# A change to a kernel

A Trainium2 kernel in raw Bass. Each change is traced through the code before it is run; then its result is given, and at the end why.

## The inputs

From the reference program:

~~~python
kernel_name = 'mk_early_fusion_embed_d2_tok_img768_r4_c01d93'
~~~

The reference program's inputs, by name, type and shape:

~~~text
x: float32 [16, 3, 112, 112]
x_txt: int32 [16, 77]
mask_BS_i1_0: int32 [16, 77]
L0_tok_W: float32 [192, 3840]
L0_tok_b: float32 [192]
L0_tok_gamma: float32 [192]
L0_tok_beta: float32 [192]
L0_txt_word_emb: float32 [30522, 192]
L0_txt_pos_emb: float32 [128, 192]
L0_txt_type_emb: float32 [2, 192]
L0_txt_ln_gamma: float32 [192]
L0_txt_ln_beta: float32 [192]
L0_attn_proj: float32 [64, 16]
L0_attn_ln1_g: float32 [192]
L0_attn_ln1_b: float32 [192]
L0_attn_ln2_g: float32 [192]
L0_attn_ln2_b: float32 [192]
L0_attn_W1: float32 [192, 768]
L0_attn_b1: float32 [768]
L0_attn_W2: float32 [768, 192]
L0_attn_b2: float32 [192]
L0_ffn_enc_w: float32 [192, 64]
L0_ffn_enc_b: float32 [64]
L0_ffn_sw_w: float32 [64, 8]
L0_ffn_sw_b: float32 [8]
L0_ffn_w1: float32 [8, 192, 64]
L0_ffn_b1: float32 [8, 64]
L0_ffn_w2: float32 [8, 64, 192]
L0_ffn_b2: float32 [8, 192]
L1_attn_W_q: float32 [192, 192]
L1_attn_W_k: float32 [192, 192]
L1_attn_W_v: float32 [192, 192]
L1_attn_W_o: float32 [192, 192]
L1_ffn_frac: float32 [2, 256]
L1_ffn_Wq: float32 [192, 192]
L1_ffn_bq: float32 [192]
L1_ffn_Wk: float32 [192, 192]
L1_ffn_bk: float32 [192]
L1_ffn_Wv: float32 [192, 192]
L1_ffn_bv: float32 [192]
L1_ffn_Wo: float32 [192, 192]
L1_ffn_bo: float32 [192]
L1_ffn_gamma: float32 []
L1_ffn_ln1_g: float32 [192]
L1_ffn_ln1_b: float32 [192]
L1_ffn_ln2_g: float32 [192]
L1_ffn_ln2_b: float32 [192]
L1_ffn_Wg: float32 [4, 192]
L1_ffn_bg: float32 [4]
L1_ffn_W1: float32 [4, 192, 768]
L1_ffn_b1: float32 [4, 768]
L1_ffn_W2: float32 [4, 768, 192]
L1_ffn_b2: float32 [4, 192]
~~~

## The kernel

This version passes the check below. Parts that the changes do not touch are left out, as marked.

~~~python
from contextlib import ExitStack
import concourse.bass as bass
from concourse import mybir
F32 = mybir.dt.float32
BF16 = mybir.dt.bfloat16
I32 = mybir.dt.int32
ALU = mybir.AluOpType
ACT = mybir.ActivationFunctionType
AX = mybir.AxisListType
B = 16
TI = 49
TW = 64 + 55
TT = 77
T = TI + TT
D = 192
KC = 96
NK = D // KC
HEADS = 12
HD = D // HEADS
HPC = KC // HD
M = 64
F = 768
FC = F // 128
G = 4
GT = G * T
NG = B // G
E0 = 8
R0 = 64
UNITS = 4
C0 = E0 * R0 // 128
E1 = 4
PF = 6
P1B = 4
(V_TOKB, V_TOKG, V_TOKBETA, V_TXTG, V_TXTB, V_L1G, V_L1B, V_L2G, V_L2B, V_FB2,
 V_N1G, V_N1B, V_N2G, V_N2B) = range(14)
def program(nc, p1, tokw, ids, types, word_emb, pos_emb, type_emb, vecs, favor_bd, f_w1, f_b1, f_w2,
            enc_w, sw_w, x_w1, x_b1, x_w2, x_b2, a_w, g_w, gate_w, m_w1, m_b1, m_w2, m_b2, gamma,
            rope, ident_in, causal_in, headmask_in, expand_in, iota_in, out):
    with ExitStack() as ctx:
        def sb(name, shape, dt=F32):
            return ctx.enter_context(nc.sbuf_tensor(name, shape, dt))
        def sem(name):
            return ctx.enter_context(nc.semaphore(name))
        bank = ctx.enter_context(nc.psum_tensor("bank", [128, 8, 512], F32))
        stream = sb("stream", [T, B, D])
        x1 = sb("x1", [T, B, D])
        vec = sb("vec", [T, 14, D])
        ident = sb("ident", [128, 128])
# ... lines 49 to 56 left out
        xs = sb("xs", [T, G, D])
        xt = sb("xt", [KC + 1, 2, NK, T])
        ot = sb("ot", [KC + 1, 2, NK, T])
        xtg = sb("xtg", [KC + 1, NK, GT])
# ... lines 61 to 63 left out
        gabs = sb("gabs", [T, 1])
        gneg = sb("gneg", [T, 1])
        w_bd = sb("w_bd", [KC, HPC * M])
        w_f1 = sb("w_f1", [KC, NK, F])
        w_fb1 = sb("w_fb1", [128, FC])
        w_f2 = sb("w_f2", [128, FC, D])
        w_enc = sb("w_enc", [KC + 1, NK, R0])
# ... lines 71 to 74 left out
        w_xb2 = sb("w_xb2", [E0, D])
        w_a = sb("w_a", [KC, NK, 4 * D])
        w_g = sb("w_g", [KC + 1, NK, 4 * D])
        w_gate = sb("w_gate", [KC + 1, NK, E1])
        w_mb1 = sb("w_mb1", [128, E1, FC])
        w_mb2 = sb("w_mb2", [E1, D])
        w_m1 = sb("w_m1", [KC, E1, NK, F])
        w_m2 = sb("w_m2", [128, E1, FC, D])
        work = sb("work", [128, PF * 5 * D])
        tokw_sb = work[:].rearrange("p (c s d) -> p c s d", c=PF, s=5)
# ... lines 85 to 88 left out
        pos = sb("pos", [TT, D])
        hid = work[:, 0:FC * GT].rearrange("p (f t) -> p f t", f=FC)
        acc = work[0:T, FC * GT:FC * GT + G * D].rearrange("p (t d) -> p t d", t=G)
        st = sb("st", [T, B, 6])
        mean = sb("mean", [T, B])
        rstd = sb("rstd", [T, B])
        var = sb("var", [T, B])
# ... lines 96 to 110 left out
        at = sb("at", [T, 2, D])
# ... lines 112 to 127 left out
        lg = sb("lg", [T, G, E0])
        pe_ = sb("pe_", [T, G, E0])
# ... lines 130 to 134 left out
        oht = sb("oht", [E0, GT])
# ... lines 136 to 139 left out
        def S(name):
            if name not in sems:
                sems[name] = sem(name)
            return sems[name]
        early = [(pos[:], pos_emb), (vec[:], vecs.partition_broadcast(T))]
        weights = [(ident[:], ident_in[0]), (w_bd[:], favor_bd), (w_f1[:], f_w1), (w_fb1[:], f_b1),
                   (w_f2[:], f_w2), (w_enc[:], enc_w), (w_sw[:], sw_w), (w_x1[:], x_w1), (w_xb1[:], x_b1),
                   (w_x2[:], x_w2), (w_xb2[:], x_b2), (iota8[:], iota_in), (w_a[:], a_w), (ropes[:], rope),
                   (headmask[:], headmask_in), (w_g[:], g_w), (gamma_sb[:], gamma.partition_broadcast(T)),
                   (w_gate[:], gate_w), (w_mb1[:], m_b1), (w_mb2[:], m_b2)]
        late = [(w_m1[:], m_w1), (w_m2[:], m_w2)]
        NW = len(weights)
        block = ctx.enter_context(nc.Block())
# ... lines 153 to 159 left out
        def _(sp):
            sp.dma_start(ids_sb[:], ids).then_inc(S("ids_in"), 16)
            sp.dma_start(types_sb[:], types).then_inc(S("ids_in"), 16)
            sp.dma_start(tokw_sb, tokw).then_inc(S("tokw_in"), 16)
            for u in range(P1B):
                sp.dma_start(p1_sb[:, u, :], p1[u]).then_inc(S(f"p1_in{u}"), 16)
                if u == 1:
                    for dst, src in early:
                        sp.dma_start(dst, src).then_inc(S("early_in"), 16)
            for k in range(P1B, B // 2):
                sp.wait_ge(S("tok_mm"), k - P1B + 1)
                sp.dma_start(p1_sb[:, k % P1B, :], p1[k]).then_inc(S(f"p1_in{k % P1B}"), 16)
            sp.wait_ge(S("txt_ready"), 1)
            sp.dma_start(stream[TI:T, :, :], txt[:]).then_inc(S("text_in"), 16)
            for h in range(2):
                place_images(sp, h, 0)
            for g in range(NG):
                sp.wait_ge(S("final"), G * g + G)
                sp.dma_start(out[G * g:G * g + G].rearrange("b t d -> t b d"), stream[:, G * g:G * g + G, :]).then_inc(S("out_done"), 16)
            sp.wait_ge(S("out_done"), 16 * NG)
        def group_loop(eng, front, slot, n):
            front(n, 0)
            with eng.Fori(0, NG - 1) as g:
                slot(g, True)
            slot(NG - 1, False)
        def inside(k):
            return not isinstance(k, int) or 0 <= k < B
        def attention_loop(eng, slot, enter=None, leave=None):
            for b in range(-3, 1):
                slot(b, b % 2)
            with eng.Fori(0, (B - 4) // 2) as i:
                if enter:
                    enter(i)
                for u in range(2):
                    slot(2 * i + (u + 1), (u + 1) % 2)
                if leave:
                    leave()
            for b in range(B - 3, B + 1):
                slot(b, b % 2)
# ... lines 199 to 247 left out
            def kernel_slot(b, u):
                if inside(b - 1):
                    pool.wait_ge(S("f_at"), b)
                    nc.gpsimd.tensor_tensor(x1[:, b - 1, :], x1[:, b - 1, :], at[:, 0, :], ALU.add).then_inc(S("f_x1sum"), 1)
                    pool.wait_ge(S("f_x1sum"), b)
                    nc.gpsimd.tensor_tensor(stream[:, b - 1, :], stream[:, b - 1, :], x1[:, b - 1, :], ALU.add).then_inc(S("f_sum"), 1)
                if inside(b + 2):
                    pool.wait_ge(S("f_xs"), b + 3)
                    nc.gpsimd.tensor_tensor(sq[:, u, :], xs[:, u, :], xs[:, u, :], ALU.mult).then_inc(S("f_sq"), 1)
                if inside(b + 1):
                    pool.wait_ge(S("f_ekexp"), b + 2)
                    nc.gpsimd.tensor_tensor(ek[:, 1 - u, :], ek[:, 1 - u, :], feps[0:T].to_broadcast([T, F]), ALU.add).then_inc(S("f_ek"), 1)
# ... lines 260 to 271 left out
        def _(dve):
            count = {"n": 0, "i": None, "per": 0, "c": 0}
            def enter(i, per):
                count.update(i=i, per=per, c=0)
            def leave(trips):
                assert count["c"] == count["per"], count
                count.update(n=count["n"] + trips * count["per"], i=None, c=0)
            def done(ins):
                ins.then_inc(S("dve_step"), 1)
                if count["i"] is None:
                    count["n"] += 1
                    dve.wait_ge(S("dve_step"), count["n"])
                else:
                    count["c"] += 1
                    dve.wait_ge(S("dve_step"), count["i"] * count["per"] + (count["n"] + count["c"]))
# ... lines 287 to 297 left out
            def count_row(P, src, b):
                nc.vector.bn_stats(st[0:P, b, :], src[0:P, b, :]).then_inc(S("stats"), 1)
# ... lines 300 to 311 left out
            def counted_norms():
                stats[0] += B
                dve.wait_ge(S("rstd_ready"), deviations(T, B, 1e-5))
            def normalise(dst, src, P, b):
                return nc.vector.tensor_scalar(dst, src, mean[0:P, bass.ts(b, 1)], rstd[0:P, bass.ts(b, 1)],
                                               ALU.subtract, ALU.mult)
# ... lines 318 to 331 left out
            def affine(x, P, n, g, b):
                done(nc.vector.tensor_tensor(x, x, vec[0:P, g, :].unsqueeze(1).to_broadcast([P, n, D]), ALU.mult))
                return nc.vector.tensor_tensor(x, x, vec[0:P, b, :].unsqueeze(1).to_broadcast([P, n, D]), ALU.add)
# ... lines 335 to 381 left out
            def per_head(x):
                return x.rearrange("p (k h) -> p k h", k=2).unsqueeze(3).to_broadcast([T, 2, HPC, M])
            feats = bank[0:T, 1:3, 0:HPC * M].rearrange("p k (h m) -> p k h m", m=M)
            def by_heads(x):
                return x.rearrange("p (k h m) -> p k h m", k=2, m=M)
# ... lines 387 to 425 left out
            dve.wait_ge(S("f_sum"), B)
            counted_norms()
            def group_tokens(n, g):
                if n == "x":
                    src, scale = stream, None
                else:
                    src, scale = x1, (V_L2G, V_L2B) if n == "n" else (V_N1G, V_N1B)
                for t in range(G):
                    ins = normalise(xs[:, t, :], src[:, 4 * g + t, :], T, 4 * g + t)
                if scale:
                    done(ins)
                    ins = affine(xs[:], T, G, *scale)
                ins.then_inc(S(n + "_xs"), 1)
            def gelu_slot(g, more):
                if more:
                    enter(g, 2 + 4)
                    dve.wait_ge(S("n_xtmm"), g + 1)
                    group_tokens("n", g + 1)
                for t in range(G):
                    b = 4 * g + t
                    dve.wait_ge(S("n_y"), b + 1)
                    done(nc.vector.tensor_tensor(at[:, t % 2, :], bank[0:T, 4 + t, 0:D], vec[:, V_FB2, :], ALU.add))
                    nc.vector.tensor_tensor(stream[:, b, :], stream[:, b, :], at[:, t % 2, :], ALU.add).then_inc(S("n_sum"), 1)
                    dve.wait_ge(S("n_sum"), b + 1)
                    count_row(T, stream, b)
                if more:
                    leave(NG - 1)
            group_loop(dve, group_tokens, gelu_slot, "n")
            def first_of(dst, values, top):
                n = values.shape[2]
                dve_top = gstat[:, top, :].unsqueeze(2).to_broadcast([T, G, n])
                done(nc.vector.tensor_reduce(gstat[:, top, :], values, AX.X, ALU.max))
                done(nc.vector.tensor_tensor(hit[:, :, 0:n], values, dve_top, ALU.is_ge))
                done(nc.vector.tensor_tensor(hit[:, :, 0:n], hit[:, :, 0:n], iota8[:, 0:n].unsqueeze(1).to_broadcast([T, G, n]), ALU.mult))
                done(nc.vector.tensor_reduce(gstat[:, 3, :], hit[:, :, 0:n], AX.X, ALU.min))
                return nc.vector.tensor_tensor(dst, hit[:, :, 0:n], gstat[:, 3, :].unsqueeze(2).to_broadcast([T, G, n]), ALU.is_equal)
            def softmax(n, logits, name, k):
                done(nc.vector.tensor_reduce(gstat[:, 0, :], logits, AX.X, ALU.max))
                nc.vector.tensor_tensor(lg[:, :, 0:n], logits, gstat[:, 0, :].unsqueeze(2).to_broadcast([T, G, n]),
                                        ALU.subtract).then_inc(S(name + "_lg"), 1)
                dve.wait_ge(S(name + "_exp"), k)
                done(nc.vector.tensor_reduce(gstat[:, 1, :], lg[:, :, 0:n], AX.X, ALU.add))
                done(nc.vector.reciprocal(gstat[:, 1, :], gstat[:, 1, :]))
                done(nc.vector.tensor_tensor(pe_[:, :, 0:n], lg[:, :, 0:n], gstat[:, 1, :].unsqueeze(2).to_broadcast([T, G, n]), ALU.mult))
# ... lines 470 to 530 left out
            def unit_scores(q):
                return bank[0:T, 4 + q, 0:3 * T].rearrange("p (h t) -> p h t", t=T)
            def unit_max(q):
                return nc.vector.tensor_reduce(smax[:, 3 * q:3 * q + 3], unit_scores(q), AX.X, ALU.max)
# ... lines 535 to 629 left out
            attention_loop(dve, standard_slot, lambda i: enter(i, 2 * (2 * 7 + 1)), lambda: leave((B - 4) // 2))
            dve.wait_ge(S("g_sum"), B)
            counted_norms()
            def expert_sums(g, e, start):
                for t in range(G):
                    dve.wait_ge(S("m_y"), 16 * g + (4 * e + t + 1))
                    if e == 2:
                        dve.wait_ge(S("m_bsum"), 4 * g + (t + 1))
                    elif e > 0:
                        dve.wait_ge(S("m_acc"), 16 * g + (4 * e + t - 3))
                    nc.vector.scalar_tensor_tensor(acc[:, t, :], bank[0:T, 4 + t, 0:D], pe_[:, t, E1 + e:E1 + e + 1],
                                                   start[:, t, :], ALU.mult, ALU.add).then_inc(S("m_acc"), 1)
            def mixture_slot(g, more):
                if more:
                    enter(g, 16 + 2 + 1 + 3 + 1 + 2)
                dve.wait_ge(S("m_logits"), g + 1)
                softmax(E1, bank[0:T, 1, 0:G * E1].rearrange("p (t e) -> p t e", e=E1), "m", g + 1)
                p4, o1, o2 = pe_[:, :, 0:E1], onehot[:, :, 0:E1], one2[:, :, 0:E1]
                done(first_of(o1, p4, 2))
                done(nc.vector.scalar_tensor_tensor(lg[:, :, 0:E1], o1, -2.0, p4, ALU.mult, ALU.add))
                done(first_of(o2, lg[:, :, 0:E1], 2))
                done(nc.vector.tensor_tensor(o1, o1, o2, ALU.add))
                nc.vector.tensor_tensor(pe_[:, :, E1:2 * E1], o1, p4, ALU.mult).then_inc(S("m_comb"), 1)
                dve.wait_ge(S("m_comb"), g + 1)
                expert_sums(g, 0, xs)
                dve.wait_ge(S("m_combt"), g + 1)
                nc.vector.tensor_copy(oht[0:E1, :], bank[0:E1, 0, 0:GT]).then_inc(S("m_combts"), 1)
                expert_sums(g, 1, acc)
                for t in range(G):
                    dve.wait_ge(S("m_acc"), 16 * g + (4 + t + 1))
                    nc.vector.tensor_tensor(acc[:, t, :], acc[:, t, :], bank[0:T, 4 + t, 256:256 + D], ALU.add).then_inc(S("m_bsum"), 1)
                if more:
                    group_tokens("m", g + 1)
                expert_sums(g, 2, acc)
                expert_sums(g, 3, acc)
                dve.wait_ge(S("m_acc"), 16 * g + 16)
                for t in range(G):
                    ins = nc.vector.bn_stats(st[:, t, :], acc[:, t, :])
                done(ins)
                moments(T, G, 1e-5, done).then_inc(S("m_var"), 1)
                dve.wait_ge(S("m_rstd"), g + 1)
                for t in range(G):
                    ins = nc.vector.tensor_scalar(acc[:, t, :], acc[:, t, :], mean[:, t:t + 1], rstd[:, t:t + 1], ALU.subtract, ALU.mult)
                done(ins)
                done(affine(acc, T, G, V_N2G, V_N2B))
                for t in range(G):
                    nc.vector.tensor_tensor(stream[:, 4 * g + t, :], stream[:, 4 * g + t, :], acc[:, t, :], ALU.add).then_inc(S("final"), 1)
                dve.wait_ge(S("final"), G * g + G)
                if more:
                    leave(NG - 1)
            group_loop(dve, group_tokens, mixture_slot, "m")
        @block.scalar
        def _(act):
            act.wait_ge(S("early_in"), 16 * len(early))
            for dst, src in weights:
                act.dma_start(dst, src).then_inc(S("weights_in"), 16)
            act.wait_ge(S("words_in1"), 16 * B)
            act.wait_ge(S("tok_mm"), P1B)
            for dst, src in late:
                act.dma_start(dst, src).then_inc(S("late_in"), 16)
            for h in range(2):
                place_images(act, h, 1)
            act.wait_ge(S("weights_in"), 16 * NW)
            act.wait_ge(S("dve_const"), 8)
            act.wait_ge(S("pool_const"), 4)
            def group_tokens(name, g):
                act.wait_ge(S(name + "_xtmm"), g + 1)
                nc.scalar.copy(xtg[0:KC, :, :], bank[0:KC, 0:2, 0:GT]).then_inc(S(name + "_xt"), 1)
            def kernel_slot(b, u):
                if inside(b + 1):
                    act.wait_ge(S("f_eq"), b + 2)
# ... lines 701 to 705 left out
                if inside(b + 2):
# ... lines 707 to 709 left out
                    if inside(b):
                        act.wait_ge(S("f_ctx"), b + 1)
                    nc.scalar.copy(va[:, u, :, 0:HD], xs[:, u, :].rearrange("p (h d) -> p h d", h=HEADS)).then_inc(S("f_va"), 1)
                if inside(b + 1):
                    act.wait_ge(S("f_eksub"), b + 2)
                    nc.scalar.activation(ek[:, 1 - u, :], ek[:, 1 - u, :], ACT.Exp).then_inc(S("f_ekexp"), 1)
            attention_loop(act, kernel_slot)
            def gelu_slot(g, more):
                for f in range(FC):
                    act.wait_ge(S("n_hmm"), FC * g + (f + 1))
                    nc.scalar.activation(hid[:, f, :], bank[:, 2 + f % 2, 0:GT], ACT.Gelu, bias=w_fb1[:, f:f + 1]).then_inc(S("n_hid"), 1)
                if more:
                    group_tokens("n", g + 1)
            group_loop(act, group_tokens, gelu_slot, "n")
            def next_tokens(k):
                act.wait_ge(S("x_xtmm"), k + 1)
                nc.scalar.copy(xtn[0:KC, :, :], bank[0:KC, 0:2, 0:GT]).then_inc(S("x_xt"), 1)
            def encoded(k):
                act.wait_ge(S("x_encmm"), k + 1)
                nc.scalar.copy(enct[0:R0, :], bank[0:R0, 0, 0:GT]).then_inc(S("x_enc"), 1)
            def take_tokens(k):
                act.wait_ge(S("x_lg"), k + 1)
# ... lines 732 to 758 left out
            def attention(n):
                def slot(b, u):
                    if inside(b + 1):
                        act.wait_ge(S(n + "_qkv"), b + 2)
                        if inside(b - 1):
                            act.wait_ge(S(n + "_pv"), b)
                        nc.scalar.copy(vals[:, 1 - u, :], bank[0:T, 0, 256:256 + D]).then_inc(S(n + "_v"), 1)
                    if inside(b) and n == "a":
                        unit_exp(n, b, u, 0)
                    if inside(b - 1):
                        act.wait_ge(S(n + "_otmm"), b)
                        nc.scalar.copy(ot[0:KC, 0, :, :], bank[0:KC, 3, 0:NK * T].rearrange("p (c t) -> p c t", c=NK)).then_inc(S(n + "_ot"), 1)
                    if inside(b + 2):
                        act.wait_ge(S(n + "_xtmm"), b + 3)
                        nc.scalar.copy(xt[0:KC, 0, :, :], bank[0:KC, 0, 0:NK * T].rearrange("p (c t) -> p c t", c=NK)).then_inc(S(n + "_xt"), 1)
                    if inside(b + 1):
                        act.wait_ge(S(n + "_qktmm"), b + 2)
                        nc.scalar.copy(qkt[:], bank[0:KC, 1, 0:2 * NK * T]).then_inc(S(n + "_qkt"), 1)
                    if inside(b):
                        for q in range(n == "a", UNITS):
                            unit_exp(n, b, u, q)
                attention_loop(act, slot)
            attention("a")
            attention("g")
            def mixture_slot(g, more):
                for e in range(E1):
                    if e == 1:
                        act.wait_ge(S("m_lg"), g + 1)
                        nc.scalar.activation(lg[:, :, 0:E1], lg[:, :, 0:E1], ACT.Exp).then_inc(S("m_exp"), 1)
                    for f in range(FC):
                        act.wait_ge(S("m_hmm"), E1 * FC * g + (FC * e + f + 1))
                        nc.scalar.activation(hid[:, f, :], bank[:, 2 + f % 2, 0:GT], ACT.Relu, bias=w_mb1[:, e, f:f + 1]).then_inc(S("m_hid"), 1)
                if more:
                    group_tokens("m", g + 1)
            group_loop(act, group_tokens, mixture_slot, "m")
        @block.tensor
        def _(pe):
            mm = nc.tensor.matmul
# ... lines 797 to 813 left out
            def transpose_group(name, g):
                pe.wait_ge(S(name + "_xs"), g + 1)
                for c in range(NK):
                    for t in range(G):
                        ins = nc.tensor.transpose(bank[0:KC, c, t * T:(t + 1) * T], xs[:, t, c * KC:(c + 1) * KC], ident[0:T, 0:T])
                ins.then_inc(S(name + "_xtmm"), 1)
# ... lines 820 to 864 left out
            attention_loop(pe, kernel_slot)
            def hidden_chunk(n, w, g, f, count):
                if f >= 2:
                    pe.wait_ge(S(n + "_hid"), count - 1)
                for c in range(NK):
                    ins = mm(bank[:, 2 + f % 2, 0:GT], w[:, c, f * 128:(f + 1) * 128], xtg[0:KC, c, :], start=(c == 0), stop=(c == NK - 1))
                ins.then_inc(S(n + "_hmm"), 1)
            def gelu_slot(g, more):
                pe.wait_ge(S("n_xt"), g + 1)
                for f in range(FC):
                    hidden_chunk("n", w_f1, g, f, FC * g + f)
                if more:
                    transpose_group("n", g + 1)
                else:
                    pe.wait_ge(S("n_sum"), G * g)
                pe.wait_ge(S("n_hid"), FC * g + (FC - 1))
                for t in range(G):
                    for f in range(FC):
                        if t == 0 and f == FC - 1:
                            pe.wait_ge(S("n_hid"), FC * g + FC)
                        ins = mm(bank[0:T, 4 + t, 0:D], hid[:, f, t * T:(t + 1) * T], w_f2[:, f, :], start=(f == 0), stop=(f == FC - 1))
                    ins.then_inc(S("n_y"), 1)
            group_loop(pe, transpose_group, gelu_slot, "n")
            def encode(k):
                pe.wait_ge(S("x_xt"), k + 1)
                for c in range(NK):
                    kc = KC + (c == NK - 1)
                    ins = mm(bank[0:R0, 0, 0:GT], w_enc[0:kc, c, :], xtn[0:kc, c, :], start=(c == 0), stop=(c == NK - 1))
                ins.then_inc(S("x_encmm"), 1)
# ... lines 894 to 976 left out
            def attention(n, w):
                def slot(b, u):
                    if inside(b - 1):
                        pe.wait_ge(S(n + "_at"), b)
                        for c in range(NK):
                            ins = nc.tensor.transpose(bank[0:KC, 3, c * T:(c + 1) * T], at[:, 0, c * KC:(c + 1) * KC], ident[0:T, 0:T])
                        ins.then_inc(S(n + "_otmm"), 1)
                    if inside(b + 2):
                        tokens(n, b + 2)
                    if inside(b + 1):
                        queries(n, b + 1)
                    if inside(b - 1):
                        pe.wait_ge(S(n + "_ot"), b)
                        for c in range(NK):
                            kc = KC + (c == NK - 1 and n == "g")
                            ins = mm(bank[0:T, 3, 256:256 + D], ot[0:kc, 0, c, :], w[0:kc, c, 3 * D:4 * D], start=(c == 0), stop=(c == NK - 1))
                        ins.then_inc(S(n + "_o"), 1)
                    if inside(b + 2):
                        projections(n, w, b + 2)
                    if inside(b):
                        transpose_probs(n, b, 0)
                        transpose_probs(n, b, 1)
                        pe.wait_ge(S(n + "_v"), b + 1)
                        unit_values(n, b, u, 0)
                    if n == "a":
                        if inside(b):
                            transpose_probs(n, b, 2)
                            unit_values(n, b, u, 1)
                            transpose_probs(n, b, 3)
                        if inside(b + 1):
                            unit_scores(n, b + 1, 0)
                        if inside(b):
                            unit_values(n, b, u, 2)
                        if inside(b + 1):
                            unit_scores(n, b + 1, 1)
                    else:
                        if inside(b):
                            unit_values(n, b, u, 1)
                        if inside(b + 1):
                            unit_scores(n, b + 1, 0)
                            unit_scores(n, b + 1, 1)
                        if inside(b):
                            transpose_probs(n, b, 2)
                            transpose_probs(n, b, 3)
                            unit_values(n, b, u, 2)
                    if inside(b + 1) and n == "g":
                        unit_scores(n, b + 1, 2)
                    if inside(b):
                        unit_values(n, b, u, 3)
                    if inside(b + 1):
                        if n == "a":
                            unit_scores(n, b + 1, 2)
                        unit_scores(n, b + 1, 3)
                attention_loop(pe, slot)
            attention("a", w_a)
            attention("g", w_g)
            def mixture_slot(g, more):
                pe.wait_ge(S("m_xt"), g + 1)
                for t in range(G):
                    for c in range(NK):
                        kc = KC + (c == NK - 1)
                        ins = mm(bank[0:T, 1, t * E1:(t + 1) * E1], xtg[0:kc, c, t * T:(t + 1) * T], w_gate[0:kc, c, :],
                                 start=(c == 0), stop=(c == NK - 1))
                ins.then_inc(S("m_logits"), 1)
                for e in range(E1):
                    for f in range(FC):
                        if e == 1 and f == FC - 1:
                            pe.wait_ge(S("m_comb"), g + 1)
                            for t in range(G):
                                ins = nc.tensor.transpose(bank[0:E1, 0, t * T:(t + 1) * T], pe_[:, t, E1:2 * E1], ident[0:T, 0:T])
                            ins.then_inc(S("m_combt"), 1)
                        hidden_chunk("m", w_m1[:, e], g, f, E1 * FC * g + (FC * e + f))
                    if more and e == 2:
                        transpose_group("m", g + 1)
                    pe.wait_ge(S("m_hid"), E1 * FC * g + (FC * e + FC - 1))
                    if e == 1:
                        pe.wait_ge(S("m_combts"), g + 1)
                    for t in range(G):
                        if e == 2:
                            pe.wait_ge(S("m_bsum"), 4 * g + (t + 1))
                        elif e > 0:
                            pe.wait_ge(S("m_acc"), 16 * g + (4 * e + t - 3))
                        for f in range(FC):
                            if t == 0 and f == FC - 1:
                                pe.wait_ge(S("m_hid"), E1 * FC * g + (FC * e + FC))
                            ins = mm(bank[0:T, 4 + t, 0:D], hid[:, f, t * T:(t + 1) * T], w_m2[:, e, f, :], start=(f == 0), stop=(f == FC - 1))
                        if e == 1:
                            ins = mm(bank[0:T, 4 + t, 256:256 + D], oht[0:E1, t * T:(t + 1) * T], w_mb2[:], start=True, stop=True)
                        ins.then_inc(S("m_y"), 1)
                pe.wait_ge(S("m_acc"), 16 * g + 16)
            pe.wait_ge(S("late_in"), 16 * len(late))
            group_loop(pe, transpose_group, mixture_slot, "m")
def kernel(**inputs):
    import numpy as np
    import concourse.bacc as bacc
# ... lines 1072 to 1086 left out
    tokw = wt.reshape(5, D, PF, 128).transpose(3, 2, 0, 1)
    def chunks(w, k=KC):
        return w.reshape(w.shape[0] // k, k, w.shape[1]).transpose(1, 0, 2)
    def with_bias(w, b):
        row = np.zeros((1, NK, w.shape[1]), w.dtype)
        row[0, NK - 1] = b
        return np.concatenate([chunks(w), row])
    vecs = np.stack([a[k] for k in (
        "L0_tok_b", "L0_tok_gamma", "L0_tok_beta", "L0_txt_ln_gamma", "L0_txt_ln_beta", "L0_attn_ln1_g",
        "L0_attn_ln1_b", "L0_attn_ln2_g", "L0_attn_ln2_b", "L0_attn_b2", "L1_ffn_ln1_g", "L1_ffn_ln1_b",
        "L1_ffn_ln2_g", "L1_ffn_ln2_b")])
    bd = np.zeros((KC, HPC * M), np.float32)
# ... lines 1099 to 1101 left out
    sign = np.tile([-1.0, 1.0], D // 2)
# ... lines 1103 to 1105 left out
    causal = np.tile(above, (1, 3)).astype(np.float32)
    headmask = np.repeat((np.arange(KC)[:, None] // HD == np.arange(HPC))[:, :, None], T, axis=2).astype(np.float32)
    expand = np.repeat(np.eye(E0, dtype=np.float32), R0, axis=1)
    iota = np.tile(np.arange(E0, dtype=np.float32) - E0, (T, 1))
# ... lines 1110 to 1112 left out
    arrays = {
        "p1": p1, "tokw": tokw, "ids": a["x_txt"].T, "types": a["mask_BS_i1_0"].T,
        "word_emb": a["L0_txt_word_emb"], "pos_emb": a["L0_txt_pos_emb"][:TT], "type_emb": a["L0_txt_type_emb"],
        "vecs": vecs, "favor_bd": bd, "f_w1": chunks(a["L0_attn_W1"]), "f_b1": a["L0_attn_b1"].reshape(FC, 128).T,
        "f_w2": chunks(a["L0_attn_W2"], 128), "enc_w": with_bias(a["L0_ffn_enc_w"], a["L0_ffn_enc_b"]),
        "sw_w": np.concatenate([a["L0_ffn_sw_w"], a["L0_ffn_sw_b"][None]]),
        "x_w1": chunks(a["L0_ffn_w1"].transpose(1, 0, 2).reshape(D, E0 * R0)),
        "x_b1": a["L0_ffn_b1"].reshape(C0, 128).T, "x_w2": chunks(a["L0_ffn_w2"].reshape(E0 * R0, D), 128),
        "x_b2": a["L0_ffn_b2"], "a_w": chunks(qkvo), "g_w": with_bias(qkvo_g, bias_g),
        "gate_w": with_bias(a["L1_ffn_Wg"].T, a["L1_ffn_bg"]),
        "m_w1": a["L1_ffn_W1"].reshape(E1, NK, KC, F).transpose(2, 0, 1, 3),
        "m_b1": a["L1_ffn_b1"].reshape(E1, FC, 128).transpose(2, 0, 1),
        "m_w2": a["L1_ffn_W2"].reshape(E1, FC, 128, D).transpose(2, 0, 1, 3), "m_b2": a["L1_ffn_b2"],
        "gamma": a["L1_ffn_gamma"].reshape(1), "rope": rope, "ident_in": eye, "causal_in": causal,
# ... lines 1127 to 1129 left out
    handles = {k: nc.dram_tensor(k, x.shape, mybir.dt.from_np(x.dtype), kind="ExternalInput").ap()
               for k, x in arrays.items()}
    out = nc.dram_tensor("out", (B, T, D), F32, kind="ExternalOutput").ap()
# ... lines 1133 to 1136 left out
~~~

## The check

Each version is built for the chip and then run in the instruction-level simulator with its race detector on. The run must end, and the outputs must be finite and agree with the reference within bounds. A version can fail by a data race, a semaphore race, a deadlock, NaN or inf, wrong values, a read of memory that it has not written, or a refusal by the build. The simulator fills memory that was never written with NaN and refuses most reads of bytes that still belong to an earlier tile.

## Change 1, to the kernel above

~~~diff
--- before.py
+++ after.py
@@ -21,6 +21,9 @@
 M = 64
 F = 768
 FC = F // 128
+HK = 64
+NH = D // HK
+FP = FC // 2
 G = 4
 GT = G * T
 NG = B // G
@@ -34,7 +37,7 @@
 (V_TOKB, V_TOKG, V_TOKBETA, V_TXTG, V_TXTB, V_L1G, V_L1B, V_L2G, V_L2B, V_FB2,
  V_N1G, V_N1B, V_N2G, V_N2B) = range(14)
 def program(nc, p1, tokw, ids, types, word_emb, pos_emb, type_emb, vecs, favor_bd, f_w1, f_b1, f_w2,
-            enc_w, sw_w, x_w1, x_b1, x_w2, x_b2, a_w, g_w, gate_w, m_w1, m_b1, m_w2, m_b2, gamma,
+            enc_w, sw_w, x_w1, x_b1, x_w2, x_b2, a_w, g_w, gate_w, gate_bias, m_w1, m_b1, m_w2, m_b2, gamma,
             rope, ident_in, causal_in, headmask_in, expand_in, iota_in, out):
     with ExitStack() as ctx:
         def sb(name, shape, dt=F32):
@@ -64,7 +67,7 @@
         gabs = sb("gabs", [T, 1])
         gneg = sb("gneg", [T, 1])
         w_bd = sb("w_bd", [KC, HPC * M])
-        w_f1 = sb("w_f1", [KC, NK, F])
+        w_f1 = sb("w_f1", [128, NH, FP, 128])
         w_fb1 = sb("w_fb1", [128, FC])
         w_f2 = sb("w_f2", [128, FC, D])
         w_enc = sb("w_enc", [KC + 1, NK, R0])
@@ -75,10 +78,11 @@
         w_xb2 = sb("w_xb2", [E0, D])
         w_a = sb("w_a", [KC, NK, 4 * D])
         w_g = sb("w_g", [KC + 1, NK, 4 * D])
-        w_gate = sb("w_gate", [KC + 1, NK, E1])
+        w_gate = sb("w_gate", [128, NH, E1])
+        gate_b = sb("gate_b", [T, E1])
         w_mb1 = sb("w_mb1", [128, E1, FC])
         w_mb2 = sb("w_mb2", [E1, D])
-        w_m1 = sb("w_m1", [KC, E1, NK, F])
+        w_m1 = sb("w_m1", [128, E1, NH, FP, 128])
         w_m2 = sb("w_m2", [128, E1, FC, D])
         work = sb("work", [128, PF * 5 * D])
         tokw_sb = work[:].rearrange("p (c s d) -> p c s d", c=PF, s=5)
@@ -89,6 +93,8 @@
         pos = sb("pos", [TT, D])
         hid = work[:, 0:FC * GT].rearrange("p (f t) -> p f t", f=FC)
         acc = work[0:T, FC * GT:FC * GT + G * D].rearrange("p (t d) -> p t d", t=G)
+        twice = work[0:T, FC * GT + G * D:FC * GT + 3 * G * D].rearrange("p (t c r d) -> p t c r d", t=G, c=NH, r=2)
+        xt3 = sb("xt3", [128, NH, GT])
         st = sb("st", [T, B, 6])
         mean = sb("mean", [T, B])
         rstd = sb("rstd", [T, B])
@@ -146,7 +152,7 @@
                    (w_f2[:], f_w2), (w_enc[:], enc_w), (w_sw[:], sw_w), (w_x1[:], x_w1), (w_xb1[:], x_b1),
                    (w_x2[:], x_w2), (w_xb2[:], x_b2), (iota8[:], iota_in), (w_a[:], a_w), (ropes[:], rope),
                    (headmask[:], headmask_in), (w_g[:], g_w), (gamma_sb[:], gamma.partition_broadcast(T)),
-                   (w_gate[:], gate_w), (w_mb1[:], m_b1), (w_mb2[:], m_b2)]
+                   (w_gate[:], gate_w), (gate_b[:], gate_bias.partition_broadcast(T)), (w_mb1[:], m_b1), (w_mb2[:], m_b2)]
         late = [(w_m1[:], m_w1), (w_m2[:], m_w2)]
         NW = len(weights)
         block = ctx.enter_context(nc.Block())
@@ -426,31 +432,33 @@
             dve.wait_ge(S("f_sum"), B)
             counted_norms()
             def group_tokens(n, g):
-                if n == "x":
-                    src, scale = stream, None
-                else:
-                    src, scale = x1, (V_L2G, V_L2B) if n == "n" else (V_N1G, V_N1B)
-                for t in range(G):
-                    ins = normalise(xs[:, t, :], src[:, 4 * g + t, :], T, 4 * g + t)
-                if scale:
-                    done(ins)
-                    ins = affine(xs[:], T, G, *scale)
+                for t in range(G):
+                    ins = normalise(xs[:, t, :], stream[:, 4 * g + t, :], T, 4 * g + t)
                 ins.then_inc(S(n + "_xs"), 1)
-            def gelu_slot(g, more):
-                if more:
-                    enter(g, 2 + 4)
-                    dve.wait_ge(S("n_xtmm"), g + 1)
-                    group_tokens("n", g + 1)
-                for t in range(G):
-                    b = 4 * g + t
-                    dve.wait_ge(S("n_y"), b + 1)
-                    done(nc.vector.tensor_tensor(at[:, t % 2, :], bank[0:T, 4 + t, 0:D], vec[:, V_FB2, :], ALU.add))
+            def doubled_tokens(n, g, scale, shift):
+                for t in range(G):
+                    ins = normalise(xs[:, t, :], x1[:, 4 * g + t, :], T, 4 * g + t)
+                done(ins)
+                done(nc.vector.tensor_tensor(xs[:], xs[:], vec[:, scale, :].unsqueeze(1).to_broadcast([T, G, D]), ALU.mult))
+                if g > 0:
+                    dve.wait_ge(S(n + "_xtmm"), G * g)
+                for r in range(2):
+                    nc.vector.tensor_tensor(twice[:, :, :, r, :], xs[:].rearrange("p t (c d) -> p t c d", d=HK),
+                                            vec[:, shift, :].rearrange("p (c d) -> p c d", d=HK).unsqueeze(1).to_broadcast([T, G, NH, HK]),
+                                            ALU.add).then_inc(S(n + "_xs"), 1)
+            def gelu_slot(g):
+                if g + 1 < NG:
+                    doubled_tokens("n", g + 1, V_L2G, V_L2B)
+                for t in range(G):
+                    b = G * g + t
+                    dve.wait_ge(S("n_y"), G * g + (t | 1) + 1)
+                    done(nc.vector.tensor_tensor(at[:, t % 2, :], bank[0:T, 4 + t // 2, t % 2 * D:(t % 2 + 1) * D], vec[:, V_FB2, :], ALU.add))
                     nc.vector.tensor_tensor(stream[:, b, :], stream[:, b, :], at[:, t % 2, :], ALU.add).then_inc(S("n_sum"), 1)
                     dve.wait_ge(S("n_sum"), b + 1)
                     count_row(T, stream, b)
-                if more:
-                    leave(NG - 1)
-            group_loop(dve, group_tokens, gelu_slot, "n")
+            doubled_tokens("n", 0, V_L2G, V_L2B)
+            for g in range(NG):
+                gelu_slot(g)
             def first_of(dst, values, top):
                 n = values.shape[2]
                 dve_top = gstat[:, top, :].unsqueeze(2).to_broadcast([T, G, n])
@@ -630,20 +638,24 @@
             attention_loop(dve, standard_slot, lambda i: enter(i, 2 * (2 * 7 + 1)), lambda: leave((B - 4) // 2))
             dve.wait_ge(S("g_sum"), B)
             counted_norms()
-            def expert_sums(g, e, start):
-                for t in range(G):
-                    dve.wait_ge(S("m_y"), 16 * g + (4 * e + t + 1))
+            def expert_sums(g, e):
+                for t in range(G):
+                    dve.wait_ge(S("m_y"), 16 * g + (4 * e + (t | 1) + 1))
                     if e == 2:
                         dve.wait_ge(S("m_bsum"), 4 * g + (t + 1))
                     elif e > 0:
                         dve.wait_ge(S("m_acc"), 16 * g + (4 * e + t - 3))
-                    nc.vector.scalar_tensor_tensor(acc[:, t, :], bank[0:T, 4 + t, 0:D], pe_[:, t, E1 + e:E1 + e + 1],
-                                                   start[:, t, :], ALU.mult, ALU.add).then_inc(S("m_acc"), 1)
-            def mixture_slot(g, more):
-                if more:
-                    enter(g, 16 + 2 + 1 + 3 + 1 + 2)
+                    start = twice[:, t, :, 0, :] if e == 0 else acc[:, t, :].rearrange("p (c d) -> p c d", d=HK)
+                    y = bank[0:T, 4 + t // 2, t % 2 * D:(t % 2 + 1) * D]
+                    nc.vector.scalar_tensor_tensor(acc[:, t, :].rearrange("p (c d) -> p c d", d=HK), y.rearrange("p (c d) -> p c d", d=HK),
+                                                   pe_[:, t, E1 + e:E1 + e + 1], start, ALU.mult, ALU.add).then_inc(S("m_acc"), 1)
+            def mixture_slot(g):
                 dve.wait_ge(S("m_logits"), g + 1)
-                softmax(E1, bank[0:T, 1, 0:G * E1].rearrange("p (t e) -> p t e", e=E1), "m", g + 1)
+                raw = lg[:, :, E1:2 * E1]
+                done(nc.vector.tensor_tensor(raw.rearrange("p (r h) e -> p h r e", h=2),
+                                             bank[0:T, 0:2, 0:2 * E1].rearrange("p h (r e) -> p h r e", e=E1),
+                                             gate_b[:].unsqueeze(1).unsqueeze(1).to_broadcast([T, 2, 2, E1]), ALU.add))
+                softmax(E1, raw, "m", g + 1)
                 p4, o1, o2 = pe_[:, :, 0:E1], onehot[:, :, 0:E1], one2[:, :, 0:E1]
                 done(first_of(o1, p4, 2))
                 done(nc.vector.scalar_tensor_tensor(lg[:, :, 0:E1], o1, -2.0, p4, ALU.mult, ALU.add))
@@ -651,17 +663,18 @@
                 done(nc.vector.tensor_tensor(o1, o1, o2, ALU.add))
                 nc.vector.tensor_tensor(pe_[:, :, E1:2 * E1], o1, p4, ALU.mult).then_inc(S("m_comb"), 1)
                 dve.wait_ge(S("m_comb"), g + 1)
-                expert_sums(g, 0, xs)
+                expert_sums(g, 0)
                 dve.wait_ge(S("m_combt"), g + 1)
                 nc.vector.tensor_copy(oht[0:E1, :], bank[0:E1, 0, 0:GT]).then_inc(S("m_combts"), 1)
-                expert_sums(g, 1, acc)
-                for t in range(G):
+                expert_sums(g, 1)
+                for t in range(G):
+                    dve.wait_ge(S("m_b"), g + 1)
                     dve.wait_ge(S("m_acc"), 16 * g + (4 + t + 1))
-                    nc.vector.tensor_tensor(acc[:, t, :], acc[:, t, :], bank[0:T, 4 + t, 256:256 + D], ALU.add).then_inc(S("m_bsum"), 1)
-                if more:
-                    group_tokens("m", g + 1)
-                expert_sums(g, 2, acc)
-                expert_sums(g, 3, acc)
+                    nc.vector.tensor_tensor(acc[:, t, :], acc[:, t, :], bank[0:T, t // 2, t % 2 * D:(t % 2 + 1) * D], ALU.add).then_inc(S("m_bsum"), 1)
+                if g + 1 < NG:
+                    doubled_tokens("m", g + 1, V_N1G, V_N1B)
+                expert_sums(g, 2)
+                expert_sums(g, 3)
                 dve.wait_ge(S("m_acc"), 16 * g + 16)
                 for t in range(G):
                     ins = nc.vector.bn_stats(st[:, t, :], acc[:, t, :])
@@ -675,9 +688,9 @@
                 for t in range(G):
                     nc.vector.tensor_tensor(stream[:, 4 * g + t, :], stream[:, 4 * g + t, :], acc[:, t, :], ALU.add).then_inc(S("final"), 1)
                 dve.wait_ge(S("final"), G * g + G)
-                if more:
-                    leave(NG - 1)
-            group_loop(dve, group_tokens, mixture_slot, "m")
+            doubled_tokens("m", 0, V_N1G, V_N1B)
+            for g in range(NG):
+                mixture_slot(g)
         @block.scalar
         def _(act):
             act.wait_ge(S("early_in"), 16 * len(early))
@@ -692,9 +705,10 @@
             act.wait_ge(S("weights_in"), 16 * NW)
             act.wait_ge(S("dve_const"), 8)
             act.wait_ge(S("pool_const"), 4)
-            def group_tokens(name, g):
-                act.wait_ge(S(name + "_xtmm"), g + 1)
-                nc.scalar.copy(xtg[0:KC, :, :], bank[0:KC, 0:2, 0:GT]).then_inc(S(name + "_xt"), 1)
+            def doubled_tokens(n, g):
+                for t in range(G):
+                    act.wait_ge(S(n + "_xtmm"), G * g + t + 1)
+                    nc.scalar.copy(xt3[:, :, t * T:(t + 1) * T], bank[:, t % 2, 0:NH * T].rearrange("p (c t) -> p c t", c=NH)).then_inc(S(n + "_xt"), 1)
             def kernel_slot(b, u):
                 if inside(b + 1):
                     act.wait_ge(S("f_eq"), b + 2)
@@ -714,13 +728,15 @@
                     act.wait_ge(S("f_eksub"), b + 2)
                     nc.scalar.activation(ek[:, 1 - u, :], ek[:, 1 - u, :], ACT.Exp).then_inc(S("f_ekexp"), 1)
             attention_loop(act, kernel_slot)
-            def gelu_slot(g, more):
+            def gelu_slot(g):
                 for f in range(FC):
-                    act.wait_ge(S("n_hmm"), FC * g + (f + 1))
-                    nc.scalar.activation(hid[:, f, :], bank[:, 2 + f % 2, 0:GT], ACT.Gelu, bias=w_fb1[:, f:f + 1]).then_inc(S("n_hid"), 1)
-                if more:
-                    group_tokens("n", g + 1)
-            group_loop(act, group_tokens, gelu_slot, "n")
+                    act.wait_ge(S("n_hmm"), FP * g + f // 2 + 1)
+                    nc.scalar.activation(hid[:, f, :], bank[:, 2 + 4 * ((FP * g + f // 2) % 2) + f % 2, 0:GT], ACT.Gelu, bias=w_fb1[:, f:f + 1]).then_inc(S("n_hid"), 1)
+                if g + 1 < NG:
+                    doubled_tokens("n", g + 1)
+            doubled_tokens("n", 0)
+            for g in range(NG):
+                gelu_slot(g)
             def next_tokens(k):
                 act.wait_ge(S("x_xtmm"), k + 1)
                 nc.scalar.copy(xtn[0:KC, :, :], bank[0:KC, 0:2, 0:GT]).then_inc(S("x_xt"), 1)
@@ -780,17 +796,20 @@
                 attention_loop(act, slot)
             attention("a")
             attention("g")
-            def mixture_slot(g, more):
+            def mixture_slot(g):
                 for e in range(E1):
                     if e == 1:
                         act.wait_ge(S("m_lg"), g + 1)
                         nc.scalar.activation(lg[:, :, 0:E1], lg[:, :, 0:E1], ACT.Exp).then_inc(S("m_exp"), 1)
                     for f in range(FC):
-                        act.wait_ge(S("m_hmm"), E1 * FC * g + (FC * e + f + 1))
-                        nc.scalar.activation(hid[:, f, :], bank[:, 2 + f % 2, 0:GT], ACT.Relu, bias=w_mb1[:, e, f:f + 1]).then_inc(S("m_hid"), 1)
-                if more:
-                    group_tokens("m", g + 1)
-            group_loop(act, group_tokens, mixture_slot, "m")
+                        pair = FP * (E1 * g + e) + f // 2
+                        act.wait_ge(S("m_hmm"), pair + 1)
+                        nc.scalar.activation(hid[:, f, :], bank[:, 2 + 4 * (pair % 2) + f % 2, 0:GT], ACT.Relu, bias=w_mb1[:, e, f:f + 1]).then_inc(S("m_hid"), 1)
+                if g + 1 < NG:
+                    doubled_tokens("m", g + 1)
+            doubled_tokens("m", 0)
+            for g in range(NG):
+                mixture_slot(g)
         @block.tensor
         def _(pe):
             mm = nc.tensor.matmul
@@ -869,22 +888,43 @@
                 for c in range(NK):
                     ins = mm(bank[:, 2 + f % 2, 0:GT], w[:, c, f * 128:(f + 1) * 128], xtg[0:KC, c, :], start=(c == 0), stop=(c == NK - 1))
                 ins.then_inc(S(n + "_hmm"), 1)
-            def gelu_slot(g, more):
-                pe.wait_ge(S("n_xt"), g + 1)
+            def doubled_tokens(n, g, ts):
+                pe.wait_ge(S(n + "_xs"), 2 * g + 2)
+                for t in ts:
+                    if t >= 2:
+                        pe.wait_ge(S(n + "_xt"), G * g + t - 1)
+                    for c in range(NH):
+                        ins = nc.tensor.transpose(bank[:, t % 2, c * T:(c + 1) * T], twice[:, t, c, :, :].rearrange("p r d -> p (r d)"), ident[0:T, 0:T])
+                    ins.then_inc(S(n + "_xtmm"), 1)
+            def hidden_pair(n, w, p, pair):
+                if pair >= 2:
+                    pe.wait_ge(S(n + "_hid"), 2 * (pair - 1))
+                for c in range(NH):
+                    for h in range(2):
+                        rows = slice(HK * h, HK * h + HK)
+                        ins = mm(bank[:, 2 + 4 * (pair % 2) + h, 0:GT], w[rows, c, p, :], xt3[rows, c, :], start=(c == 0), stop=(c == NH - 1))
+                ins.then_inc(S(n + "_hmm"), 1)
+            def outputs(n, w, t, chunks):
                 for f in range(FC):
-                    hidden_chunk("n", w_f1, g, f, FC * g + f)
-                if more:
-                    transpose_group("n", g + 1)
-                else:
-                    pe.wait_ge(S("n_sum"), G * g)
-                pe.wait_ge(S("n_hid"), FC * g + (FC - 1))
-                for t in range(G):
-                    for f in range(FC):
-                        if t == 0 and f == FC - 1:
-                            pe.wait_ge(S("n_hid"), FC * g + FC)
-                        ins = mm(bank[0:T, 4 + t, 0:D], hid[:, f, t * T:(t + 1) * T], w_f2[:, f, :], start=(f == 0), stop=(f == FC - 1))
-                    ins.then_inc(S("n_y"), 1)
-            group_loop(pe, transpose_group, gelu_slot, "n")
+                    if t == 0:
+                        pe.wait_ge(S(n + "_hid"), chunks + f + 1)
+                    ins = mm(bank[0:T, 4 + t // 2, t % 2 * D:(t % 2 + 1) * D], hid[:, f, t * T:(t + 1) * T], w[:, f, :], start=(f == 0), stop=(f == FC - 1))
+                ins.then_inc(S(n + "_y"), 1)
+            def gelu_slot(g):
+                pe.wait_ge(S("n_xt"), G * g + G)
+                for p in range(FP):
+                    hidden_pair("n", w_f1, p, FP * g + p)
+                if g + 1 < NG:
+                    doubled_tokens("n", g + 1, (0, 1))
+                for t in range(G):
+                    if t % 2 == 0 and g > 0:
+                        pe.wait_ge(S("n_sum"), G * (g - 1) + t + 2)
+                    outputs("n", w_f2, t, FC * g)
+                    if t == 1 and g + 1 < NG:
+                        doubled_tokens("n", g + 1, (2, 3))
+            doubled_tokens("n", 0, range(G))
+            for g in range(NG):
+                gelu_slot(g)
             def encode(k):
                 pe.wait_ge(S("x_xt"), k + 1)
                 for c in range(NK):
@@ -1030,42 +1070,42 @@
                 attention_loop(pe, slot)
             attention("a", w_a)
             attention("g", w_g)
-            def mixture_slot(g, more):
-                pe.wait_ge(S("m_xt"), g + 1)
-                for t in range(G):
-                    for c in range(NK):
-                        kc = KC + (c == NK - 1)
-                        ins = mm(bank[0:T, 1, t * E1:(t + 1) * E1], xtg[0:kc, c, t * T:(t + 1) * T], w_gate[0:kc, c, :],
-                                 start=(c == 0), stop=(c == NK - 1))
+            def mixture_slot(g):
+                pe.wait_ge(S("m_xt"), G * g + G)
+                for r in range(G // 2):
+                    for c in range(NH):
+                        for h in range(2):
+                            rows = slice(HK * h, HK * h + HK)
+                            t = 2 * r + h
+                            ins = mm(bank[0:T, h, r * E1:(r + 1) * E1], xt3[rows, c, t * T:(t + 1) * T], w_gate[rows, c, :],
+                                     start=(c == 0), stop=(c == NH - 1))
                 ins.then_inc(S("m_logits"), 1)
                 for e in range(E1):
-                    for f in range(FC):
-                        if e == 1 and f == FC - 1:
+                    for p in range(FP):
+                        if e == 1 and p == FP - 1:
                             pe.wait_ge(S("m_comb"), g + 1)
                             for t in range(G):
                                 ins = nc.tensor.transpose(bank[0:E1, 0, t * T:(t + 1) * T], pe_[:, t, E1:2 * E1], ident[0:T, 0:T])
                             ins.then_inc(S("m_combt"), 1)
-                        hidden_chunk("m", w_m1[:, e], g, f, E1 * FC * g + (FC * e + f))
-                    if more and e == 2:
-                        transpose_group("m", g + 1)
-                    pe.wait_ge(S("m_hid"), E1 * FC * g + (FC * e + FC - 1))
+                        hidden_pair("m", w_m1[:, e], p, FP * (E1 * g + e) + p)
+                    if e == E1 - 1 and g + 1 < NG:
+                        pe.wait_ge(S("m_bsum"), G * g + G)
+                        doubled_tokens("m", g + 1, (0, 1))
+                    for t in range(G):
+                        if t % 2 == 0 and E1 * g + e > 0:
+                            pe.wait_ge(S("m_acc"), G * (E1 * g + e - 1) + t + 2)
+                        outputs("m", w_m2[:, e], t, FC * (E1 * g + e))
+                        if t == 1 and e == E1 - 1 and g + 1 < NG:
+                            doubled_tokens("m", g + 1, (2, 3))
                     if e == 1:
                         pe.wait_ge(S("m_combts"), g + 1)
-                    for t in range(G):
-                        if e == 2:
-                            pe.wait_ge(S("m_bsum"), 4 * g + (t + 1))
-                        elif e > 0:
-                            pe.wait_ge(S("m_acc"), 16 * g + (4 * e + t - 3))
-                        for f in range(FC):
-                            if t == 0 and f == FC - 1:
-                                pe.wait_ge(S("m_hid"), E1 * FC * g + (FC * e + FC))
-                            ins = mm(bank[0:T, 4 + t, 0:D], hid[:, f, t * T:(t + 1) * T], w_m2[:, e, f, :], start=(f == 0), stop=(f == FC - 1))
-                        if e == 1:
-                            ins = mm(bank[0:T, 4 + t, 256:256 + D], oht[0:E1, t * T:(t + 1) * T], w_mb2[:], start=True, stop=True)
-                        ins.then_inc(S("m_y"), 1)
-                pe.wait_ge(S("m_acc"), 16 * g + 16)
+                        for t in range(G):
+                            ins = mm(bank[0:T, t // 2, t % 2 * D:(t % 2 + 1) * D], oht[0:E1, t * T:(t + 1) * T], w_mb2[:], start=True, stop=True)
+                        ins.then_inc(S("m_b"), 1)
             pe.wait_ge(S("late_in"), 16 * len(late))
-            group_loop(pe, transpose_group, mixture_slot, "m")
+            doubled_tokens("m", 0, range(G))
+            for g in range(NG):
+                mixture_slot(g)
 def kernel(**inputs):
     import numpy as np
     import concourse.bacc as bacc
@@ -1087,6 +1127,9 @@
     tokw = wt.reshape(5, D, PF, 128).transpose(3, 2, 0, 1)
     def chunks(w, k=KC):
         return w.reshape(w.shape[0] // k, k, w.shape[1]).transpose(1, 0, 2)
+    def paired(w):
+        n = w.shape[1] // 256
+        return w.reshape(NH, HK, n, 2, 128).transpose(3, 1, 0, 2, 4).reshape(128, NH, n, 128)
     def with_bias(w, b):
         row = np.zeros((1, NK, w.shape[1]), w.dtype)
         row[0, NK - 1] = b
@@ -1113,14 +1156,14 @@
     arrays = {
         "p1": p1, "tokw": tokw, "ids": a["x_txt"].T, "types": a["mask_BS_i1_0"].T,
         "word_emb": a["L0_txt_word_emb"], "pos_emb": a["L0_txt_pos_emb"][:TT], "type_emb": a["L0_txt_type_emb"],
-        "vecs": vecs, "favor_bd": bd, "f_w1": chunks(a["L0_attn_W1"]), "f_b1": a["L0_attn_b1"].reshape(FC, 128).T,
+        "vecs": vecs, "favor_bd": bd, "f_w1": paired(a["L0_attn_W1"]), "f_b1": a["L0_attn_b1"].reshape(FC, 128).T,
         "f_w2": chunks(a["L0_attn_W2"], 128), "enc_w": with_bias(a["L0_ffn_enc_w"], a["L0_ffn_enc_b"]),
         "sw_w": np.concatenate([a["L0_ffn_sw_w"], a["L0_ffn_sw_b"][None]]),
         "x_w1": chunks(a["L0_ffn_w1"].transpose(1, 0, 2).reshape(D, E0 * R0)),
         "x_b1": a["L0_ffn_b1"].reshape(C0, 128).T, "x_w2": chunks(a["L0_ffn_w2"].reshape(E0 * R0, D), 128),
         "x_b2": a["L0_ffn_b2"], "a_w": chunks(qkvo), "g_w": with_bias(qkvo_g, bias_g),
-        "gate_w": with_bias(a["L1_ffn_Wg"].T, a["L1_ffn_bg"]),
-        "m_w1": a["L1_ffn_W1"].reshape(E1, NK, KC, F).transpose(2, 0, 1, 3),
+        "gate_w": np.tile(a["L1_ffn_Wg"].T.reshape(NH, HK, E1).transpose(1, 0, 2), (2, 1, 1)), "gate_bias": a["L1_ffn_bg"],
+        "m_w1": np.stack([paired(w) for w in a["L1_ffn_W1"]], axis=1),
         "m_b1": a["L1_ffn_b1"].reshape(E1, FC, 128).transpose(2, 0, 1),
         "m_w2": a["L1_ffn_W2"].reshape(E1, FC, 128, D).transpose(2, 0, 1, 3), "m_b2": a["L1_ffn_b2"],
         "gamma": a["L1_ffn_gamma"].reshape(1), "rope": rope, "ident_in": eye, "causal_in": causal,
~~~

### Trace

**Step 1. The diff in order.**
- Constants HK=64, NH=3 and FP=3. `program` gains `gate_bias`.
- `w_f1` becomes [128,3,3,128], `w_gate` [128,3,4] and `w_m1` [128,4,3,3,128]. `gate_b` [126,4] and `xt3` [128,3,504] are new, and `twice` is a view of `work`.
- Weights list: one more DMA.
- DVE n phase: `doubled_tokens`, two `n_xs` increments per group, y read from banks 4 and 5, loops unrolled.
- DVE m phase: y from banks 4/5, logits from banks 0/1 plus `gate_b`, start from `twice`, bias sums from banks 0/1, new wait on `m_b`.
- ACT: four copies per group into `xt3`; hidden chunks from banks 2/3 or 6/7.
- PE: doubled transposes, `hidden_pair` on 64-row tiles, `outputs` packed two per bank, gate and bias matmuls in banks 0/1, `m_b`.
- Host: `paired`, tiled gate weights, stacked `m_w1`.

**Step 2. Space and views.** `work` has 6*5*192 = 5760 columns. `hid` takes 3024, `acc` ends at 3792, and `twice` ends at 3792+1536 = 5328. Its shape 4*3*2*64 is 1536. In bytes per partition, `xt3` adds 6048, `gate_b` 16 and `w_gate` 16, while `w_f1` loses 1536 and `w_m1` loses 6144, so the total shrinks. Lines 85 to 88 and 96 to 110 are left out, so other views of `work` cannot be seen. The writes to `twice` come after `f_sum >= B` or `g_sum >= B`, when the attention phases have finished.

**Step 3. Weight layout.** `paired` reshapes to (c, d, p, h, col) and transposes to (h, d, c, p, col). Rows 64h..64h+63 therefore hold hidden chunk 2p+h. ACT reads chunk f from bank 2+4*(pair%2)+f%2 with pair based on f//2, and its bias column is f. These agree. `twice` row (r d) transposes to partition 64r+d, so both halves of `xt3` hold the same 64 features. The gate weights are tiled twice to match. Each matmul takes both operands from the same start partition, 0 or 64.

**Step 4. Row tiles and banks.** Do two row tiles write one bank together? The Trainium skill's PSUM page warns that different row tiles must not write one bank at once. In `hidden_pair`, h=0 and h=1 go to banks 2 and 3, or 6 and 7. Gate tokens with h=0 go to bank 0 and those with h=1 to bank 1. No pair shares a bank. Bias matmuls all use rows 0 to 3. In bank 4, t=1's start clears bits only after t=0's group is complete, and the columns are 0:192 and 192:384.

**Step 5. n phase by numbers.** At g=0 PE transposes t=0 and 1 into banks 0 and 1. For t=2 it waits `n_xt >= 1`, for t=3 `n_xt >= 2`. The slot waits `n_xt >= 4`. Pairs 0 and 1 use banks 2/3 and 6/7; pair 2 waits `n_hid >= 2`, exactly pair 0's chunks. `outputs` waits `n_hid` from 1 to 6. DVE at t=0 waits `n_y >= 2`, so neither half of bank 4 is still being written. At g=1, t=0 waits `n_sum >= 2` and t=2 waits `n_sum >= 4`. At g=3 the gates are 10 and 12, covering the removed `pe.wait_ge(S("n_sum"), G * g)` at 12.

Can `xt3` be overwritten early? ACT's copies for g+1 wait for transposes issued after all hidden pairs, and matmuls complete in program order by the Trainium skill's TensorE page. The same order protects `hid`: the next pair's `hmm` increment follows every output matmul.

**Step 6. Cycle in n?** PE in slot g needs `n_xs >= 2g+4`. DVE supplies it at the start of its slot g, after `n_xtmm >= 4(g+1)`. Those transposes were issued in slot g-1, or in the front for g=0. ACT finishes the six chunks before waiting for the transposes of t=2,3, which follow outputs 0 and 1. No cycle appears.

**Step 7. Same-engine reuse of `xs`.** After the front, DVE goes straight into `doubled_tokens("n", 1, ...)`. The two adds reading `xs` carry only `n_xs`; the next `normalise` writes `xs` with no DVE wait between. Is that a race? The previous write, the multiply, went through `done`, so there is neither a write-write nor a read-after-write hazard. What remains is a later write after an earlier read on one queue. The Trainium skill's Vector page measures stale reads only for a reader behind a writer, and calls the queue strict FIFO; it does not report this direction failing. Both accesses stream the free dimension in order, but the page does not promise this order outright, so a risk remains. For g=1 to 2, `n_y` passed through PE's wait on `n_xs` and orders them.

**Step 8. `twice` itself.** Overwriting for g+1 waits `n_xtmm >= G*(g+1)`, all four transposes of g. In m, DVE reads `twice` for e=0 after `m_logits`, which PE reached past `m_xs >= 2g+2`. DVE overwrites it after its `m_acc` waits in the bias loop. Both closed.

**Step 9. m phase, banks 0/1.** The gate matmuls follow `m_xt >= 4g+4`. DVE reads the logits before `m_comb`, and the combination transposes wait for `m_comb`. DVE copies them to `oht` and increments `m_combts`; PE waits for that before the bias matmuls. DVE waits `m_b >= g+1` before reading. The next group's transposes wait `m_bsum >= 4g+4`. Every turnover has its line.

**Step 10. m phase, banks 4/5.** At g=0, e=1, t=0 waits `m_acc >= 2` and t=2 waits 4. At g=3, e=3, t=0 waits 4*14+2 = 58. DVE waits `m_y` at 16g+4e+2 or +4. The removed `m_acc >= 16g+16` is replaced by 16g+14 and 16g+16 in the next slot. At e=2, DVE needs `m_bsum` and has issued those adds already. `doubled_tokens("m", g+1)` needs transposes from the previous slot. PE's e=3 pairs need ACT only. No cycle.

**Step 11. Operands and values.** Raw logits map t=2r+h to bank h, columns 4r, and `(r h)` restores the order. The patterns have three free dimensions, as does `per_head`. Each DVE operation has at most one PSUM input. `raw` uses columns 4:8 of `lg`, disjoint from ACT's 0:4. `gate_b` is loaded before `m_logits` through ACT's `weights_in` wait, with `NW` taken from the list. The unrolled `done` calls take the `count["i"] is None` branch, so later counts follow.

**Step 12. Weighing.** No certain fault appears. The riskiest new access is the unguarded rewrite of `xs` at n, g=0 to 1; only the in-order Vector queue orders it, together with `done` on the preceding multiply. The riskiest cross-engine one is the reuse of banks 0/1, closed by `pe.wait_ge(S("m_bsum"), G * g + G)`. The forecast is a pass, with a data race as the main alternative.

Verdict before the run: it passes the check (chance of passing: 76 in 100).

### Result

The version failed with a data race.

~~~text
RaceCondition: Single-core race (core 0)
WRITE(xs) without proper synchronization with prior op READ(xs) which is DVE instruction #448, but this WRITE is only synchronized with DVE instructions through #446.
Prior Instruction I-1002 : DVE TensorTensor out=[dt.float32@work_set+3856:[[5760, 126], [128, 12], [1, 64]]] in=[dt.float32@xs_set:[[768, 126], [1, 768]], dt.float32@vec_set+1536:[[2688, 126], [0, 4], [1, 192]]] op=AluOpType.add  update:S[n_xs]++1
Current Instruction I-1003 : DVE TensorScalarPtr out=[dt.float32@xs_set:[[768, 126], [1, 192]]] in=[dt.float32@x1_set+768:[[3072, 126], [1, 192]], dt.float32@mean_set+4:[[16, 126], [1, 1]], dt.float32@rstd_set+4:[[16, 126], [1, 1]]] op0=AluOpType.subtract reverse0=False op1=AluOpType.mult reverse1=False apply_transpose=False is_tensor_scalar_addr=False is_scalar_tensor_tensor=False is_tensor_tensor_scan=False negate_second_output=False 
~~~

## Trying a fix

Step 7 found this. `READ(xs)`, #448, is the r=1 add; the unsynchronized `WRITE(xs)` is the first `normalise` of `doubled_tokens("n", 1, ...)`. DVE's waits reach only #446, the multiply under `done`. A wait for `n_xs >= 2` must precede that write.

~~~diff
--- before.py
+++ after.py
@@ -437,4 +437,6 @@
                 ins.then_inc(S(n + "_xs"), 1)
             def doubled_tokens(n, g, scale, shift):
+                if g > 0:
+                    dve.wait_ge(S(n + "_xs"), 2 * g)
                 for t in range(G):
                     ins = normalise(xs[:, t, :], x1[:, 4 * g + t, :], T, 4 * g + t)
~~~

Each call issues two `n + "_xs"` increments, so `2 * g` counts exactly the adds of all earlier groups, both readers of `xs` included. Those adds are already issued, so the wait cannot close a cycle, and no count or space changes. For g=2, 3 and in m, it repeats order that PE already gives. The remaining risk is a later fault hidden by this early stop, in the packed banks or in left-out views of `work`. Chance of passing: 84 in 100.

The patched version passed the check.

The run confirms that waiting for `n_xs` at `2 * g` removes the race; the patched version was not run on a chip. It cures the fault and gives up only the overlap of the last add with the next `normalise`. The cause's "must precede that write" is too strong: moving `dve.wait_ge(S(n + "_xtmm"), G * g)` above the `normalise` loop would serve, since PE first passes `n_xs`, but would hold those writes for the transposes.

## Why change 1 failed

The rule comes from the message: a Vector write needs a wait or an explicit drain that covers the prior Vector read, even on one engine. Before the change `dve.wait_ge(S("n_xtmm"), g + 1)` gave that order ahead of `group_tokens("n", g + 1)`. Whether a chip is harmed stays unclear: the Trainium skill's Vector page measures missing waits for a read behind a write, and says that an instruction that is not held starts earlier than the drain gap.

The trace in hindsight. Step 7 found the exact pair, granted that a risk remains, and still leaned on the queue: "What remains is a later write after an earlier read on one queue." Issue order was taken as completion order, although the check looks for an ordering wait. The old kernel would have shown the need: its wait for `n_xtmm` stood before any write to `xs` for the next group, so `xs` was rewritten only after its readers. The diff moved that wait below the `xs` writes, and no step listed it as removed.

Step 7 also claims that both accesses stream in order. By the skill's Vector page an fp32 `tensor_scalar` within SBUF may use both ports, the second starting halfway, here at column 96 of 192, so that comfort was unfounded. Step 7 also credits the words "strict FIFO" to the Vector page; they stand on the TensorE and PSUM pages, and they describe the queue, not the completion of reads.

Its account of groups 1 to 2 is true, though it omits a nearer guard, the `done` on the `at` add in the previous slot. Step 12 named the pair as riskiest and still ranked it below a pass.

To carry over. When double-buffering or re-staging moves a cross-engine wait, check each buffer it used to protect, and look for a completion wait or an explicit drain between the last Vector read of a buffer and the next Vector write to it, because this race detector does not accept queue order between two such Vector instructions.
